# A change to a kernel

A Trainium2 kernel in raw Bass. Each change is traced through the code before it is run; then its result is given, and at the end why.

## The inputs

From the reference program:

~~~python
kernel_name = 'mk_conv_preact_d4_conv_nhwc256_r4_08f536'
~~~

The reference program's inputs, by name, type and shape:

~~~text
x: float32 [8, 16, 16, 64]
L0_conv_weight: float32 [144, 16, 16]
L0_conv_bias: float32 [16, 16]
L0_conv_gamma: float32 [16]
L0_conv_beta: float32 [16]
L0_conv_alpha: float32 [1]
L1_conv_Wq: float32 [64, 64]
L1_conv_Wk: float32 [64, 64]
L1_conv_Wv: float32 [64, 64]
L1_conv_w_lr: float32 [64]
L1_conv_w_forget: float32 [64]
L1_conv_w_eta: float32 [64]
L1_conv_w1_0: float32 [64, 128]
L1_conv_w2_0: float32 [128, 64]
L1_conv_w1_1: float32 [64, 128]
L1_conv_w2_1: float32 [128, 64]
L2_conv_W_qkv: float32 [192, 64]
L3_conv_in_w: float32 [64, 192]
L3_conv_in_b: float32 [192]
L3_conv_out_w: float32 [64, 64]
L3_conv_out_b: float32 [64]
L3_conv_gamma: float32 [64]
L3_conv_beta: float32 [64]
~~~

## The kernel

This version passes the check below. Parts that the changes do not touch are left out, as marked.

~~~python
from contextlib import ExitStack
import numpy as np
import concourse.bass as bass
from concourse import mybir
F32 = mybir.dt.float32
BF16 = mybir.dt.bfloat16
ALU = mybir.AluOpType
ACT = mybir.ActivationFunctionType
AX_X = mybir.AxisListType.X
B, H, W, C = 8, 16, 16, 64
BH, J = 2, 4
HW = H * W
POS = J * HW
NT = 2 * POS
P = 128
E1 = 128
NS = H
TOK = B * W
# ... lines 19 to 21 left out
BANK = 512
GEPS = 1e-5
GC = 0.044715
GS = float(np.sqrt(2.0 / np.pi))
# ... lines 26 to 39 stand in the diff
    return at
NCONST = _const_layout()
# ... lines 42 to 44 left out
    for name, width in (("conv_bias", 2), ("conv_gamma", 2), ("conv_beta", 2), ("conv_alpha", 1), ("wk", P), ("wv", P),
                        ("wq", P), ("gates", 6), ("mats_e", 3 * C), ("w1_0", E1), ("attn_q", P),
                        ("attn_k", P), ("attn_v", P), ("scan_w", 3 * P), ("scan_b", 3), ("out_w", P), ("out_b", 1),
                        ("ln_gamma", 1), ("ln_beta", 1)):
# ... lines 49 to 52 left out
def conv_attn_scan_kernel(nc, xs_d, band_d, const_d, param_d, out_d):
    ctx = ExitStack()
    with ctx:
        def sb(name, shape):
            return ctx.enter_context(nc.sbuf_tensor(name, shape, F32))
        sems = {}
        def sem(name):
            if name not in sems:
                sems[name] = ctx.enter_context(nc.semaphore(name))
            return sems[name]
        ps = ctx.enter_context(nc.psum_tensor("ps", [P, 8, BANK], F32))
# ... lines 64 to 66 left out
        def cst(name, rows=P):
            a, b = CONST_COLS[name]
            return const[0:rows, a:b]
        def par(name):
            a, b = PARAM_COLS[name]
            return param[:, a:b]
        ident = cst("ident")
# ... lines 74 to 87 left out
        conv_cols, mem_cols, att_cols = carve(arena_conv), carve(arena_mem), carve(arena_att)
# ... lines 89 to 92 left out
        inv512 = sb("inv512", [P, P])
        gst = sb("gst", [P, 4, 256])
        xpad = conv_cols(2, B, C + 2)
# ... lines 96 to 106 left out
        nsm = sb("nsm", [P, 8, J])
        kraw = sb("kraw", [P, POS])
# ... lines 109 to 119 stand in the diff
        eta_e = sb("eta_e", [P, NS * 8])
# ... lines 121 to 160 stand in the diff
        w10m = sb("w10m", [P, E1])
        w11m = sb("w11m", [P, E1])
# ... lines 163 to 171 left out
        rs = att_cols(P)
        attx = (qraw, qt)
# ... lines 174 to 179 stand in the diff
        mem_again, att_again, conv_again = carve(arena_mem), carve(arena_att), carve(arena_conv)
        lam = mem_again(B * ROW)
# ... lines 182 to 186 left out
        fb = conv_again(HW * (B + 1))
# ... lines 188 to 194 stand in the diff
        og = uf
# ... lines 196 to 226 left out
        def _(pool):
# ... lines 228 to 277 stand in the diff
            separators(lam, H)
# ... lines 279 to 294 left out
            def both_along_h(n):
                cols = slice(2 * n * ROW, 2 * (n + 1) * ROW)
# ... lines 297 to 310 left out
        def _(act):
# ... lines 312 to 320 left out
            for m in range(2):
                act.activation(relu_p[:, m, :], ps[:, m, :], ACT.Relu, bias=csm[:, 5, m:m + 1],
                               scale=csm[:, 4, m:m + 1]).then_inc(sem("relu"), 1)
                act.activation(relu_n[:, m, :], ps[:, m, :], ACT.Relu, bias=csm[:, 7, m:m + 1],
                               scale=csm[:, 6, m:m + 1]).then_inc(sem("relu"), 1)
            act.wait_ge(sem("x1_tp"), 1)
            for n in (1, 0):
                if n == 0:
                    act.wait_ge(sem("bn_part"), 2)
                act.activation(xc[:, n * BANK:(n + 1) * BANK], ps[:, 2 + n, :], ACT.Copy).then_inc(sem("x1_ready"), 1)
            act.wait_ge(sem("nvar"), 1)
            act.activation(nsm[:, 2, :], nsm[:, 1, :], ACT.Sqrt, bias=cst("eps")).then_inc(sem("nstd"), 1)
            act.preload_act_table_set("gelu_apprx_tanh_and_others")
            act.wait_ge(sem("gate_done"), 1)
            act.activation(gates[:, :], psf[0:6, 0:POS], ACT.Tanh, scale=0.5).then_inc(sem("gate_sig"), 1)
            act.wait_ge(sem("kq_done"), 1)
            act.activation(sq[:, :, :], ps[:, 2:4, :], ACT.Square).then_inc(sem("kq_sq"), 1)
            act.preload_act_table_set("sqrt_and_others")
            act.activation(kraw[:, :], psf[:, 2 * BANK:4 * BANK], ACT.Copy).then_inc(sem("kraw"), 1)
            act.wait_ge(sem("kq_sum"), 1)
# ... lines 341 to 390 stand in the diff
                for n in range(4):
                    act.wait_ge(sem("zf_done"), 4 * i + n + 1)
                    act.activation(uf[:, n * BANK:(n + 1) * BANK], ps[:, UP_BANKS[i][n], :], ACT.Gelu_apprx_tanh).then_inc(sem("uf_ready"), 1)
                if i == 0:
                    act.wait_ge(sem("wm_tp"), 2)
                    act.activation(w11m[:, :], ps[:, 6, 0:E1], ACT.Copy).then_inc(sem("wm_ready"), 1)
            act.wait_ge(sem("nvar"), 2)
            act.activation(nsm[:, 2, :], nsm[:, 1, :], ACT.Sqrt, bias=cst("eps")).then_inc(sem("nstd"), 1)
            act.wait_ge(sem("pool_set"), POOL_SET["kv"])
            act.wait_ge(sem("aqkv_done"), 3)
            act.activation(vpad[:, :, 3:3 + H, 3:3 + W], bhw(psf[:, 4 * BANK:6 * BANK], J), ACT.Copy).then_inc(sem("av_ready"), 1)
            dph_scale = float((C // NHD) ** -0.5)
            for half, (first, end) in enumerate(EXP_PARTS):
                act.wait_ge(sem("sub_ready"), half + 1)
                act.activation(ex[:, first * P:end * P], att[:, first:end, :].rearrange("p k n -> p (k n)"), ACT.Exp,
                               scale=dph_scale).then_inc(sem("exp_done"), 1)
# ... lines 407 to 419 left out
            act.wait_ge(sem("pool_set"), POOL_SET["scan"])
# ... lines 421 to 453 left out
        def _(dve):
            linked = [0]
            def link(ins):
                linked[0] += 1
                ins.then_inc(sem("dve_link"), 1)
                dve.wait_ge(sem("dve_link"), linked[0])
# ... lines 460 to 468 left out
            dve.wait_ge(sem("pool_set"), POOL_SET["xpad"])
# ... lines 470 to 505 left out
            def group_norm(n):
# ... lines 507 to 529 left out
                dve.tensor_tensor(nsm[:, 1, :], nsm[:, 1, :], nsm[:, 3, :], ALU.subtract).then_inc(sem("nvar"), 1)
                dve.wait_ge(sem("nstd"), n + 1)
                link(dve.reciprocal(nsm[:, 5, :], nsm[:, 2, :]))
                for j in range(J):
# ... lines 534 to 544 stand in the diff
               .then_inc(sem("vals"), 1)
            dve.wait_ge(sem("kq_norm"), 1)
            link(dve.tensor_scalar(k_inv[:, :], k_inv[:, :], 1e-12, None, ALU.max))
# ... lines 548 to 554 stand in the diff
                s = slice(64 * b2, 64 * b2 + 64)
                last = dve.tensor_tensor(kbd[:, :].rearrange("p (t j g w) -> p g t j w", t=NS, j=J, g=BH)[s, b2],
                                         kraw[s, :].rearrange("p (j t w) -> p t j w", j=J, t=NS),
                                         psf[s, 2 * BANK:4 * BANK].rearrange("p (j t w) -> p t j w", j=J, t=NS), ALU.mult)
            last.then_inc(sem("kbd_ready"), 1)
            dve.wait_ge(sem("coef_ps"), 1)
            for i, buf in ((0, eta_e), (1, keep_e)):
                dve.tensor_copy(buf[:, :].rearrange("p (t j g) -> p g j t", t=NS, j=J),
                                ps[:, 1, 128 * i:128 * i + 128].rearrange("p (g j t) -> p g j t", g=BH, j=J))
# ... lines 564 to 649 stand in the diff
            dve.wait_ge(sem("w11_new"), NS + 1)
            dve.wait_ge(sem("w20_new"), NS + 1)
# ... lines 652 to 660 stand in the diff
            dve.tensor_tensor(hf[:, :], psf[:, 4 * BANK:6 * BANK], qt[:, :], ALU.add).then_inc(sem("hf_ready"), 1)
            dve.wait_ge(sem("hf_ready"), 1)
            link(dve.tensor_tensor(xh[:, :], xc[:, :], hf[:, :], ALU.add))
# ... lines 664 to 666 left out
            dve.tensor_scalar(wout[0:C, :], par("out_w")[0:C, 0:C], par("ln_gamma")[0:C], None, ALU.mult).then_inc(sem("wout"), 1)
            dve.wait_ge(sem("pool_set"), POOL_SET["kv"] - 1)
            dve.wait_ge(sem("aqkv_done"), 1)
            dve.tensor_copy(kpad[:, :, 3:3 + H, 3:3 + W], bhw(psf[:, 2 * BANK:4 * BANK], J)).then_inc(sem("ak_ready"), 1)
# ... lines 671 to 725 left out
            dve.tensor_copy(cm[:, 0:C], cst("center"))
# ... lines 727 to 774 left out
        def _(pe):
# ... lines 776 to 778 left out
            pe.wait_ge(sem("pool_set"), POOL_SET["zero"])
            keep_warm(0, 7)
            pe.wait_ge(sem("pool_set"), POOL_SET["inv512"])
# ... lines 782 to 838 left out
            def turn_all(at, src):
                for i in range(2 * J):
                    mm = pe.transpose(psf[:, at * BANK + i * P:at * BANK + (i + 1) * P], src[:, i * P:(i + 1) * P], ident)
# ... lines 842 to 844 left out
            project(6, par("wv"), xn).then_inc(sem("v_done"), 1)
# ... lines 846 to 856 left out
            for j in range(J):
                mm = pe.matmul(ps[:, 1, 384:384 + NS], cst("tok_sel", 6)[:, j * P:(j + 1) * P], vals[:, j * NS:(j + 1) * NS],
                               start=(j == 0), stop=(j == J - 1))
            mm.then_inc(sem("coef_ps"), 1)
            pe.wait_ge(sem("kq_sq"), 2)
            pe.wait_ge(sem("kq_norm"), 1)
            square_sums(2 * J * BH).then_inc(sem("kq_sum"), 1)
# ... lines 864 to 965 stand in the diff
            pe.wait_ge(sem("q_spread"), 1)
# ... lines 967 to 969 left out
            def up(w, src, i):
                for n in range(4):
                    bh, half = n // 2, n % 2
# ... lines 973 to 976 left out
            def down(w, bank, i):
                for n in range(4):
                    bh, half = n // 2, n % 2
                    pe.wait_ge(sem("uf_ready"), 4 * i + n + 1)
                    mm = pe.matmul(ps[64 * bh:64 * bh + 64, bank + half, :], w, uf[:, n * BANK:(n + 1) * BANK], start=True, stop=True)
# ... lines 982 to 987 stand in the diff
            down(wme[:, 0, :], 4, 0)
# ... lines 989 to 997 left out
            project(2, par("attn_k"), xn, 1).then_inc(sem("aqkv_done"), 1)
            project(0, par("attn_q"), xn).then_inc(sem("aqkv_done"), 1)
            project(4, par("attn_v"), xn).then_inc(sem("aqkv_done"), 1)
            for n in range(NK):
# ... lines 1002 to 1004 left out
                for half in range(2):
                    for i in range(J):
                        mm = pe.matmul(psf[32 * i:32 * i + 32, 2 * BANK + n * P:2 * BANK + (n + 1) * P],
# ... lines 1008 to 1081 left out
            for q in range(2):
                for b in range(B):
                    i = q * B + b
                    mm = pe.matmul(psf[:, i * P:(i + 1) * P], tot[:, (2 * b + q) * P:(2 * b + q + 1) * P], cm[:, :], start=True, stop=True)
                    if b % 4 == 3:
                        mm.then_inc(sem("out_mm"), 1)
def _constants():
    c = np.zeros((P, NCONST), np.float32)
    def put(name, value):
        a, b = CONST_COLS[name]
        v = np.asarray(value, np.float32).reshape(-1, b - a)
# ... lines 1093 to 1100 stand in the diff
    put("dup64", i[:, None] % 64 == i[None] % 64)
    ch = 2 * (i // 4) + i % 2
# ... lines 1103 to 1109 stand in the diff
        half[3 * b2 + 2, 0, b2] = 1
        half[3 * b2 + 1, 1, b2] = 1
        for j in range(J):
            tok[3 * b2, j, j, b2] = 1
# ... lines 1114 to 1119 left out
    for half in range(2):
# ... lines 1121 to 1141 left out
    def put(name, value):
        a, b = PARAM_COLS[name]
        blk[:, a:b] = np.asarray(value).reshape(P, b - a)
    def rows16(v):
        return np.repeat(np.asarray(v).reshape(2, 8), 16, axis=1).T
# ... lines 1147 to 1178 left out
~~~

## The check

Each version is built for the chip and then run in the instruction-level simulator with its race detector on. The run must end, and the outputs must be finite and agree with the reference within bounds. A version can fail by a data race, a semaphore race, a deadlock, NaN or inf, wrong values, a read of memory that it has not written, or a refusal by the build. The simulator fills memory that was never written with NaN and refuses most reads of bytes that still belong to an earlier tile. The race detector takes semaphore waits and drains, with what follows from them, as order. Queue order serves between TensorE's matmuls and transposes, except in the row-tile case below; on another engine it does not order a compute instruction's write after an earlier compute instruction's read, whatever the distance. It also counts as data races, when nothing orders them, two engines on one PSUM bank and 32-partition quadrant, reads included; two matmuls from different row tiles of one tiling mode into one bank and quadrant; and two Pool instructions in which different Q7 cores both read or both write the same 16 partitions, the cores being counted from each operand's start partition. A wait on an engine's compute instruction covers its earlier compute instructions. Most reads of SBUF or PSUM bytes last written under another tensor's name are refused, padding included.

## Change 1, to the kernel above

~~~diff
--- before.py
+++ after.py
@@ -26,14 +26,15 @@
 EXP_PARTS = ((0, 4), (4, NK))
 NORM_BANK = (7, 7, 5)
 UP_BANKS = ((0, 1, 3, 7), (0, 1, 2, 3))
-POOL_SET = {"zero": 1, "inv512": 2, "xpad": 3, "bd": 10, "kv": 12, "scan": 16}
+POOL_SET = {"zero": 1, "inv512": 2, "xpad": 3, "bd": 5, "kv": 7, "scan": 11}
+MOMENTUM = ((0, BANK // 2), (0, 0), (2, BANK // 2), (2, 0))
 GRAD_SCALE = 2.0 / (W * C)
 MAX_LR = 0.1
 CONST_COLS = {}
 def _const_layout():
     at = 0
-    for name, width in (("ident", P), ("twice", P), ("own_half", P), ("pair_half", P), ("sum16", P), ("ones64", P), ("dup64", P),
-                        ("center", C), ("center_t", P), ("block_j", J), ("half_sel", 2 * P), ("tok_sel", J * P), ("gate_scale", 2),
+    for name, width in (("ident", P), ("pair_half", P), ("sum16", P), ("ones64", P), ("dup64", P),
+                        ("center", C), ("center_t", P), ("half_sel", 2 * P), ("tok_sel", J * P), ("gate_scale", 2),
                         ("eps", 1), ("head_sum", 2 * 32)):
         CONST_COLS[name] = (at, at + width)
         at += width
@@ -109,11 +110,11 @@
         qraw = sb("qraw", [P, POS])
         nrm = sb("nrm", [P, POS])
         qt = sb("qt", [P, POS])
-        kbd = sb("kbd", [P, NS * TOK])
-        vbd = sb("vbd", [P, NS * TOK])
+        k_all = sb("kbd", [P, (NS + 1) * TOK])
+        kbd = k_all[:, 0:NS * TOK]
+        k_now = sb("k_now", [P, P])
+        v_neg = sb("v_neg", [P, NS * TOK])
         silu_ex = sb("silu_ex", [P, NT])
-        k_now = sb("k_now", [P, P])
-        k_tok = sb("k_tok", [P, P])
         gates = sb("gates", [6, POS])
         gsum = sb("gsum", [6, J * NS])
         vals = sb("vals", [6, J * NS])
@@ -121,40 +122,33 @@
         keep_e = sb("keep_e", [P, NS * 8])
         eta_d = sb("eta_d", [P, NS * J])
         keep_d = sb("keep_d", [P, NS * J])
-        keep_now = sb("keep_now", [P, 12])
         lrn = sb("lrn", [P, NS])
-        lrh = sb("lrh", [P, NS])
         we = mem_cols(3, 8 * C)
         w10 = mem_cols(J * E1)
         wd = mem_cols(3, J * E1)
         qe = mem_cols(3, 8 * C)
         q10 = mem_cols(J * E1)
+        tok_lr = mem_cols(4, P)
+        tok_raw = mem_cols(4, P)
+        dz0_tok = mem_cols(P)
+        dh_tok = mem_cols(P)
+        mem_cols(BANK + 2 * P)
         zero = sb("zero", [P, BANK])
         zero_bf = zero[:, 0:BANK // 2].bitcast(BF16)
         act_u = sb("act_u", [P, 2, P])
         z_sq = sb("z_sq", [P, 2, P])
-        z_cp = sb("z_cp", [P, 2, P])
         z_y = sb("z_y", [P, 2, P])
-        z_t = sb("z_t", [P, 2, P])
-        z_t2 = sb("z_t2", [P, 2, P])
-        z_s1 = sb("z_s1", [P, 2, P])
-        z_s2 = sb("z_s2", [P, 2, P])
         z_g = sb("z_g", [P, 2, P])
+        z_e = sb("z_e", [P, 2, P])
+        z_f = sb("z_f", [P, 2, P])
+        z_p = sb("z_p", [P, 2, P])
+        z_t0 = sb("z_t0", [P, 2, P])
         h1bd = sb("h1bd", [P, P])
-        h1mv = sb("h1mv", [P, P])
-        h1_tok = sb("h1_tok", [P, P])
-        spread_now = sb("spread_now", [P, J])
         k_inv = sb("k_inv", [P, 2 * J * BH])
         q_inv = sb("q_inv", [P, 2 * J * BH])
         rbd = sb("rbd", [P, P])
         dhbd = sb("dhbd", [P, P])
         dz1 = sb("dz1", [P, P])
-        u_tok = sb("u_tok", [P, 2, P])
-        dz_tok = sb("dz_tok", [P, 3, P])
-        k_fbd = mem_cols(BANK)
-        h1_fbd = mem_cols(BANK)
-        r_fbd = mem_cols(BANK)
-        dh_fbd = mem_cols(BANK)
         wme = sb("wme", [P, 3, C])
         wms = sb("wms", [P, 3, C])
         w11s = sb("w11s", [P, 2, C])
@@ -174,6 +168,12 @@
         ex = silu_ex[:, 0:NK * P]
         acc = hf
         prod = (prod2[:, 0], prod2[:, 1], uf[:, 0:POS], uf[:, POS:2 * POS])
+        def momentum(m, pairs=slice(0, 2)):
+            bank, col = MOMENTUM[m]
+            return ps[:, bank + pairs.start:bank + pairs.stop, col:col + BANK // 2]
+        def two_banks(buf):
+            return buf.rearrange("p (b n) -> p b n", b=2)
+        th1 = ps[:, 4, P:2 * P]
         def acc_half(i):
             return slice(i * POS // 2, (i + 1) * POS // 2)
         ROW = W * (H + 1)
@@ -188,7 +188,7 @@
         rb = sb("rb", [P, HW * (B + 1)])
         tot = conv_again(NT)
         xrow = mem_again(2, J, P)
-        sig_i = vbd
+        sig_i = v_neg
         silu = silu_ex
         rest = kbd
         forget_neg = sb("forget_neg", [P, 1])
@@ -228,50 +228,42 @@
             pool.memset(zero[:, :], 0.0).then_inc(sem("pool_set"), 1)
             pool.memset(inv512[:, :], 1.0 / 512.0).then_inc(sem("pool_set"), 1)
             pool.memset(xpad[:, :, :, :], 0.0).then_inc(sem("pool_set"), 1)
-            pool.memset(kbd[:, :], 0.0).then_inc(sem("pool_set"), 1)
-            pool.memset(vbd[:, :], 0.0).then_inc(sem("pool_set"), 1)
-            pool.memset(h1bd[:, :], 0.0).then_inc(sem("pool_set"), 1)
-            pool.memset(rbd[:, :], 0.0).then_inc(sem("pool_set"), 1)
-            pool.memset(dhbd[:, :], 0.0).then_inc(sem("pool_set"), 1)
-            pool.memset(r_fbd[:, :], 0.0).then_inc(sem("pool_set"), 1)
-            pool.memset(u_tok[:, 1, :], 0.0).then_inc(sem("pool_set"), 1)
+            pool.memset(k_all[:, :], 0.0).then_inc(sem("pool_set"), 1)
+            pool.memset(v_neg[:, :], 0.0).then_inc(sem("pool_set"), 1)
             pool.memset(kpad[:, :, :, :], 0.0).then_inc(sem("pool_set"), 1)
             pool.memset(vpad[:, :, :, :], 0.0).then_inc(sem("pool_set"), 1)
             pool.wait_ge(sem("const_in"), 16)
             pool.wait_ge(sem("coef_ready"), 1)
             with pool.Fori(0, NS) as t:
-                pool.wait_ge(sem("g10"), t + 1)
-                pool.wait_ge(sem("coef_ready"), 1)
-                pool.tensor_copy(k_now[:, :], kbd[:, bass.ts(t, P)]).then_inc(sem("k_now"), 1)
-                pool.tensor_copy(keep_now[:, 0:8], keep_e[:, bass.ts(t, 8)]).then_inc(sem("keep_now"), 1)
-                pool.tensor_copy(keep_now[:, 8:12], keep_d[:, bass.ts(t, J)]).then_inc(sem("keep_now"), 1)
-                pool.tensor_tensor(spread_now[:, :], cst("block_j"), lrh[:, bass.ds(t, 1)].broadcast_to([P, J]),
-                                   ALU.mult).then_inc(sem("keep_now"), 1)
-                pool.wait_ge(sem("keep_now"), 3 * t + 3)
-                def kept_part(m, new, done):
+                def kept_part(m, new):
                     pool.wait_ge(sem(new), t + 1)
                     pool.tensor_tensor(qe[:, m, :].rearrange("p (b d) -> p b d", b=8),
                                        we[:, m, :].rearrange("p (b d) -> p b d", b=8),
-                                       keep_now[:, 0:8].unsqueeze(2).broadcast_to([P, 8, C]),
-                                       ALU.mult).then_inc(sem(done), 1)
-                kept_part(1, "w11_new", "q_11")
-                kept_part(0, "w20_new", "q_20")
-                pool.wait_ge(sem("h1_ready"), t + 1)
-                pool.wait_ge(sem("v_ready"), 2)
-                pool.tensor_tensor(h1mv[:, :], h1bd[:, :], vbd[:, bass.ts(t, P)], ALU.subtract).then_inc(sem("h1mv"), 1)
-                pool.wait_ge(sem("k_tok"), t + 1)
-                pool.tensor_tensor(k_fbd[:, :].rearrange("p (j n) -> p j n", j=J),
-                                   k_tok[:, :].unsqueeze(1).broadcast_to([P, J, P]),
-                                   spread_now[:, :].unsqueeze(2).broadcast_to([P, J, P]), ALU.mult).then_inc(sem("k_fbd"), 1)
-                kept_part(2, "w21_new", "q_21")
-                pool.wait_ge(sem("w10_new"), t + 1)
+                                       keep_e[:, bass.ts(t, 8)].unsqueeze(2).broadcast_to([P, 8, C]),
+                                       ALU.mult).then_inc(sem("kept_" + new), 1)
+                def slope_factor(i, squared, ready, done):
+                    pool.wait_ge(sem(squared), t + 1)
+                    pool.tensor_scalar(z_e[:, i, :], z_sq[:, i, :], 6.0 * GC * GS, 2.0 * GS, ALU.mult, ALU.add).then_inc(sem("pool_link"), 1)
+                    pool.wait_ge(sem(ready), t + 1)
+                    pool.wait_ge(sem("pool_link"), 5 * t + 3 * i + 1)
+                    pool.tensor_tensor(z_f[:, i, :], z_e[:, i, :], act_u[:, i, :], ALU.mult).then_inc(sem("pool_link"), 1)
+                    pool.wait_ge(sem("pool_link"), 5 * t + 3 * i + 2)
+                    pool.tensor_scalar(z_g[:, i, :], z_f[:, i, :], -1.0, None, ALU.add).then_inc(sem(done), 1)
+                kept_part(1, "w11_new")
+                pool.wait_ge(sem("w10_new"), 2 * t + 2)
                 pool.tensor_tensor(q10[:, :].rearrange("p (j e) -> p j e", j=J), w10[:, :].rearrange("p (j e) -> p j e", j=J),
-                                   keep_now[:, 8:12].unsqueeze(2).broadcast_to([P, J, E1]),
-                                   ALU.mult).then_inc(sem("q_10"), 1)
-                pool.wait_ge(sem("h1_tok"), t + 1)
-                pool.tensor_tensor(h1_fbd[:, :].rearrange("p (j n) -> p j n", j=J),
-                                   h1_tok[:, :].unsqueeze(1).broadcast_to([P, J, P]),
-                                   spread_now[:, :].unsqueeze(2).broadcast_to([P, J, P]), ALU.mult).then_inc(sem("h1_fbd"), 1)
+                                   keep_d[:, bass.ts(t, J)].unsqueeze(2).broadcast_to([P, J, E1]),
+                                   ALU.mult).then_inc(sem("kept_w10_new"), 1)
+                slope_factor(0, "z0_sq", "u0_ready", "factor0")
+                pool.wait_ge(sem("tanh0"), t + 1)
+                pool.tensor_scalar(z_t0[:, 1, :], z_t0[:, 0, :], -1.0, None, ALU.add).then_inc(sem("pool_link"), 1)
+                pool.wait_ge(sem("factor0"), t + 1)
+                pool.wait_ge(sem("pool_link"), 5 * t + 3)
+                pool.tensor_tensor(z_p[:, 0, :], z_t0[:, 1, :], z_g[:, 0, :], ALU.mult).then_inc(sem("slope0"), 1)
+                pool.wait_ge(sem("slope0"), t + 1)
+                slope_factor(1, "z1_sq", "u1_ready", "factor1")
+                kept_part(0, "w20_new")
+                kept_part(2, "w21_new")
             def separators(buf, length):
                 pool.memset(buf[:, :].rearrange("p (n s) -> p n s", s=length + 1)[:, :, 0], 0.0).then_inc(sem("pool_set"), 1)
             pool.wait_ge(sem("hf_done"), 2)
@@ -341,50 +333,50 @@
             act.activation(k_inv[:, :], ps[:, 0, 0:2 * J * BH], ACT.Sqrt).then_inc(sem("kq_norm"), 1)
             act.wait_ge(sem("kq_done"), 2)
             act.activation(sq[:, :, :], ps[:, 4:6, :], ACT.Square).then_inc(sem("kq_sq"), 1)
-            act.wait_ge(sem("pool_set"), POOL_SET["bd"] - 2)
+            act.wait_ge(sem("pool_set"), POOL_SET["bd"])
             act.wait_ge(sem("v_done"), 1)
             for b2 in range(BH):
-                act.activation(vbd[:, :].rearrange("p (t j g w) -> p g t j w", t=NS, j=J, g=BH)[64 * b2:64 * b2 + 64, b2],
+                act.activation(v_neg[:, :].rearrange("p (t j g w) -> p g t j w", t=NS, j=J, g=BH)[64 * b2:64 * b2 + 64, b2],
                                psf[64 * b2:64 * b2 + 64, 6 * BANK:8 * BANK].rearrange("p (j t w) -> p t j w", j=J, t=NS),
-                               ACT.Copy).then_inc(sem("v_ready"), 1)
+                               ACT.Copy, scale=-1.0).then_inc(sem("v_ready"), 1)
             act.activation(qraw[:, :], psf[:, 4 * BANK:6 * BANK], ACT.Copy).then_inc(sem("qraw"), 1)
             act.wait_ge(sem("kq_sum"), 2)
             act.activation(q_inv[:, :], ps[:, 0, 2 * J * BH:4 * J * BH], ACT.Sqrt).then_inc(sem("kq_norm"), 1)
             act.preload_act_table_set("gelu_apprx_tanh_and_others")
+            act.wait_ge(sem("kbd_ready"), 1)
+            act.activation(k_now[:, :], k_all[:, 0:P], ACT.Copy).then_inc(sem("k_now"), 1)
             with act.Fori(0, NS) as t:
-                def hidden(i, done, ready, kept):
+                def hidden(i, done, ready, squared):
                     act.wait_ge(sem(done), t + 1)
                     act.activation(act_u[:, i, :], ps[:, 4, P * i:P * i + P], ACT.Gelu_apprx_tanh).then_inc(sem(ready), 1)
-                    act.activation(z_sq[:, i, :], ps[:, 4, P * i:P * i + P], ACT.Square)
-                    act.activation(z_cp[:, i, :], ps[:, 4, P * i:P * i + P], ACT.Copy).then_inc(sem(kept), 1)
-                def tanh(i, y, th):
+                    act.activation(z_sq[:, i, :], ps[:, 4, P * i:P * i + P], ACT.Square).then_inc(sem(squared), 1)
+                def tanh(i, out, y, th):
                     act.wait_ge(sem(y), t + 1)
-                    act.activation(z_t[:, i, :], z_y[:, i, :], ACT.Tanh, scale=GS * GC).then_inc(sem(th), 1)
-                def tanh_sq(i, th, t2):
-                    act.wait_ge(sem(th), t + 1)
-                    act.activation(z_t2[:, i, :], z_t[:, i, :], ACT.Square).then_inc(sem(t2), 1)
-                def turned(m, bank, tp, cp):
+                    act.activation(out, z_y[:, i, :], ACT.Tanh, scale=GS * GC).then_inc(sem(th), 1)
+                def turned(m, tp, cp, scale=1.0):
                     act.wait_ge(sem(tp), t + 1)
-                    act.activation(wd[:, m, :], ps[:, bank, :], ACT.Copy).then_inc(sem(cp), 1)
-                def token_rows(out, bank, col, tp, done):
-                    act.wait_ge(sem(tp), t + 1)
-                    act.activation(out, ps[:, bank, col:col + P], ACT.Copy).then_inc(sem(done), 1)
-                hidden(0, "z0_done", "u0_ready", "z0_kept")
-                turned(1, 7, "w11_tp", "w11_d")
-                token_rows(k_tok[:, :], 6, 0, "k_tp", "k_tok")
-                token_rows(u_tok[:, 0, :], 7, P, "u0_tp", "u0_tok")
-                tanh(0, "y0", "tanh0")
-                tanh_sq(0, "tanh0", "t2_0")
-                hidden(1, "z1_done", "u1_ready", "z1_kept")
-                turned(2, 6, "w21_tp", "w21_d")
-                token_rows(h1_tok[:, :], 7, 0, "h1_tp", "h1_tok")
-                tanh(1, "y1", "tanh1")
-                tanh_sq(1, "tanh1", "t2_1")
-                token_rows(u_tok[:, 1, :], 7, P, "u1_tp", "u1_tok")
-                turned(0, 6, "w20_tp", "w20_d")
-                act.wait_ge(sem("dz1_tp"), t + 1)
-                act.activation(dz_tok[:, 1:3, :], ps[:, 6, 2 * P:4 * P].rearrange("p (s n) -> p s n", s=2), ACT.Copy)\
-                   .then_inc(sem("dz1_tok"), 1)
+                    act.activation(wd[:, m, :], ps[:, 6, :], ACT.Copy, scale=scale).then_inc(sem(cp), 1)
+                def evicted(out, bank, col, done, ready):
+                    act.wait_ge(sem(done), t + 1)
+                    act.activation(out, ps[:, bank, col:col + P], ACT.Copy).then_inc(sem(ready), 1)
+                hidden(0, "z0_done", "u0_ready", "z0_sq")
+                turned(1, "w11_tp", "w11_d")
+                tanh(0, z_t0[:, 0, :], "y0", "tanh0")
+                evicted(h1bd[:, :], 5, 0, "h1_ps", "h1_ready")
+                turned(2, "w21_tp", "w21_d", -0.5)
+                hidden(1, "z1_done", "u1_ready", "z1_sq")
+                evicted(rbd[:, :], 5, P, "h2_ps", "r_ready")
+                tanh(1, th1, "y1", "tanh1")
+                act.wait_ge(sem("lr_tp"), t + 1)
+                act.activation(tok_lr[:, :, :], ps[:, 7, :].rearrange("p (s n) -> p s n", s=4), ACT.Copy,
+                               scale=lrn[:, bass.ds(t, 1)]).then_inc(sem("tok_lr"), 1)
+                turned(0, "w20_tp", "w20_d", -0.5)
+                evicted(dhbd[:, :], 4, 3 * P, "dh1_ps", "dh1_ready")
+                act.wait_ge(sem("raw_tp"), t + 1)
+                act.activation(tok_raw[:, 0:3, :], ps[:, 7, 0:3 * P].rearrange("p (s n) -> p s n", s=3), ACT.Copy)\
+                   .then_inc(sem("tok_raw"), 1)
+                evicted(dh_tok[:, :], 6, 0, "dh1_tp", "dh_tok")
+                act.activation(k_now[:, :], k_all[:, bass.ds(t * P + P, P)], ACT.Copy).then_inc(sem("k_now"), 1)
             act.wait_ge(sem("wm_tp"), 1)
             act.activation(w10m[:, :], ps[:, 6, 0:E1], ACT.Copy, scale=1.0 / B).then_inc(sem("wm_ready"), 1)
             for i in range(2):
@@ -534,11 +526,11 @@
                     dve.tensor_scalar(xn[:, j * HW:(j + 1) * HW], xc[:, j * HW:(j + 1) * HW], nsm[:, 0, j:j + 1],
                                       nsm[:, 5, j:j + 1], ALU.subtract, ALU.mult).then_inc(sem("xn_ready"), 1)
             group_norm(0)
-            for m, new, buf in ((0, "w20_new", we), (1, "w11_new", we), (2, "q_21", qe)):
-                dve.tensor_copy(buf[:, m, :].rearrange("p (b d) -> p b d", b=8),
-                                par("mats_e")[:, m * C:(m + 1) * C].unsqueeze(1).broadcast_to([P, 8, C])).then_inc(sem(new), 1)
-            dve.tensor_copy(w10[:, :].rearrange("p (j e) -> p j e", j=J), par("w1_0").unsqueeze(1).broadcast_to([P, J, E1]))\
-               .then_inc(sem("w10_new"), 1)
+            for m, new in ((1, "w11_new"), (0, "w20_new"), (2, "w21_new")):
+                dve.tensor_copy(qe[:, m, :].rearrange("p (b d) -> p b d", b=8),
+                                par("mats_e")[:, m * C:(m + 1) * C].unsqueeze(1).broadcast_to([P, 8, C])).then_inc(sem("kept_" + new), 1)
+            dve.tensor_copy(q10[:, :].rearrange("p (j e) -> p j e", j=J), par("w1_0").unsqueeze(1).broadcast_to([P, J, E1]))\
+               .then_inc(sem("kept_w10_new"), 1)
             dve.wait_ge(sem("gate_sig"), 1)
             link(dve.tensor_reduce(gsum[:, :], gates[:, :].rearrange("p (n w) -> p n w", w=W), AX_X, ALU.add))
             dve.tensor_scalar(vals[:, :], gsum[:, :], cst("gate_scale", 6)[:, 0:1], cst("gate_scale", 6)[:, 1:2], ALU.mult, ALU.add)\
@@ -548,7 +540,7 @@
             link(dve.reciprocal(k_inv[:, :], k_inv[:, :]))
             dve.tensor_copy(nrm[:, :].rearrange("p (n c) -> p n c", c=C),
                             k_inv[:, :].unsqueeze(2).broadcast_to([P, 2 * J * BH, C])).then_inc(sem("k_spread"), 1)
-            dve.wait_ge(sem("pool_set"), POOL_SET["bd"] - 2)
+            dve.wait_ge(sem("pool_set"), POOL_SET["bd"])
             dve.wait_ge(sem("kraw"), 1)
             dve.wait_ge(sem("inv_tp"), 1)
             for b2 in range(BH):
@@ -564,86 +556,64 @@
             for i, buf in ((0, eta_d), (1, keep_d)):
                 dve.tensor_copy(buf[:, :].rearrange("p (t j) -> p j t", t=NS),
                                 ps[:, 1, 256 + 64 * i:320 + 64 * i].rearrange("p (j t) -> p j t", j=J))
-            dve.tensor_copy(lrn[:, :], ps[:, 1, 384:384 + NS])
-            dve.tensor_scalar(lrh[:, :], ps[:, 1, 384:384 + NS], 0.5, None, ALU.mult).then_inc(sem("coef_ready"), 1)
+            dve.tensor_copy(lrn[:, :], ps[:, 1, 384:384 + NS]).then_inc(sem("coef_ready"), 1)
             dve.wait_ge(sem("kq_norm"), 2)
             link(dve.tensor_scalar(q_inv[:, :], q_inv[:, :], 1e-12, None, ALU.max))
             link(dve.reciprocal(q_inv[:, :], q_inv[:, :]))
             dve.tensor_copy(hf[:, :].rearrange("p (n c) -> p n c", c=C),
                             q_inv[:, :].unsqueeze(2).broadcast_to([P, 2 * J * BH, C])).then_inc(sem("q_spread"), 1)
-            dve.wait_ge(sem("m_zero"), 3)
-            dve.wait_ge(sem("g10"), 1)
             dve.wait_ge(sem("coef_ready"), 1)
+            for grad in ("g10", "g21", "g11", "g20"):
+                dve.wait_ge(sem(grad), 1)
+            def updated(m, new, grad, count):
+                dve.wait_ge(sem(grad), count)
+                dve.wait_ge(sem("kept_" + new), count)
+                dve.tensor_tensor(two_banks(we[:, m, :]), momentum(m), two_banks(qe[:, m, :]), ALU.add).then_inc(sem(new), 1)
+            def updated_w10(half, count):
+                dve.wait_ge(sem("g10"), count)
+                dve.wait_ge(sem("kept_w10_new"), count)
+                cols = slice(half * BANK // 2, (half + 1) * BANK // 2)
+                dve.tensor_tensor(w10[:, cols], momentum(3, slice(half, half + 1)), q10[:, cols], ALU.add).then_inc(sem("w10_new"), 1)
             with dve.Fori(0, NS) as t:
                 def mom_scale(m):
+                    v = momentum(m)
                     if m < 3:
-                        v = ps[:, m, :].rearrange("p (b d) -> p b d", b=8)
-                        dve.tensor_tensor(v, v, eta_e[:, bass.ts(t, 8)].unsqueeze(2).broadcast_to([P, 8, C]), ALU.mult)\
-                           .then_inc(sem("scaled"), 1)
+                        v = v.rearrange("p b (i d) -> p b i d", d=C)
+                        eta = eta_e[:, bass.ts(t, 8)].rearrange("p (b i) -> p b i", b=2).unsqueeze(3).broadcast_to([P, 2, 4, C])
                     else:
-                        v = ps[:, 3, :].rearrange("p (j e) -> p j e", j=J)
-                        dve.tensor_tensor(v, v, eta_d[:, bass.ts(t, J)].unsqueeze(2).broadcast_to([P, J, E1]), ALU.mult)\
-                           .then_inc(sem("scaled"), 1)
-                def arg(i, kept, y):
-                    dve.wait_ge(sem(kept), t + 1)
-                    dve.scalar_tensor_tensor(z_y[:, i, :], z_sq[:, i, :], 1.0 / GC, z_cp[:, i, :], ALU.add, ALU.mult)\
+                        v = v.rearrange("p b (i e) -> p b i e", e=E1)
+                        eta = eta_d[:, bass.ts(t, J)].rearrange("p (b i) -> p b i", b=2).unsqueeze(3).broadcast_to([P, 2, 2, E1])
+                    dve.tensor_tensor(v, v, eta, ALU.mult).then_inc(sem("scaled"), 1)
+                def arg(i, squared, y):
+                    dve.wait_ge(sem(squared), t + 1)
+                    dve.scalar_tensor_tensor(z_y[:, i, :], z_sq[:, i, :], 1.0 / GC, ps[:, 4, P * i:P * i + P], ALU.add, ALU.mult)\
                        .then_inc(sem(y), 1)
-                def slope_1(i, t2):
-                    dve.wait_ge(sem(t2), t + 1)
-                    dve.scalar_tensor_tensor(z_s1[:, i, :], z_t2[:, i, :], -1.0, z_cp[:, i, :], ALU.add, ALU.mult).then_inc(sem("slope"), 1)
-                def slope_2(i):
-                    dve.wait_ge(sem("slope"), 6 * t + 3 * i + 1)
-                    dve.scalar_tensor_tensor(z_s2[:, i, :], z_sq[:, i, :], 1.0 / (3.0 * GC), z_s1[:, i, :], ALU.add, ALU.mult)\
-                       .then_inc(sem("slope"), 1)
-                def slope_3(i):
-                    dve.wait_ge(sem("slope"), 6 * t + 3 * i + 2)
-                    dve.scalar_tensor_tensor(z_g[:, i, :], z_s2[:, i, :], -3.0 * GC * GS, z_t[:, i, :], ALU.mult, ALU.add)\
-                       .then_inc(sem("slope"), 1)
-                def by_pair(out, col, tp, done, scale):
-                    dve.wait_ge(sem(tp), t + 1)
-                    dve.scalar_tensor_tensor(out[:, :].rearrange("p (j n) -> p j n", j=J),
-                                             ps[:, 7, col:col + P].unsqueeze(1).broadcast_to([P, J, P]), scale,
-                                             cst("block_j").unsqueeze(2).broadcast_to([P, J, P]), ALU.mult, ALU.mult)\
-                       .then_inc(sem(done), 1)
-                def updated(m, grad, q, done):
-                    dve.wait_ge(sem(grad), t + (1 if m < 3 else 2))
-                    dve.wait_ge(sem(q), t + 1)
-                    if m < 3:
-                        dve.tensor_tensor(we[:, m, :], ps[:, m, :], qe[:, m, :], ALU.add).then_inc(sem(done), 1)
-                    else:
-                        dve.tensor_tensor(w10[:, :], ps[:, 3, :], q10[:, :], ALU.add).then_inc(sem(done), 1)
+                updated(1, "w11_new", "g11", t + 1)
+                updated_w10(0, t + 1)
+                updated_w10(1, t + 1)
+                updated(0, "w20_new", "g20", t + 1)
+                arg(0, "z0_sq", "y0")
+                updated(2, "w21_new", "g21", t + 1)
                 mom_scale(1)
-                dve.wait_ge(sem("h1_ps"), t + 1)
-                dve.tensor_tensor(h1bd[:, :], ps[:, 5, 0:P], cst("own_half"), ALU.mult).then_inc(sem("h1_ready"), 1)
-                arg(0, "z0_kept", "y0")
-                updated(2, "g21", "q_21", "w21_new")
                 mom_scale(2)
-                slope_1(0, "t2_0")
-                arg(1, "z1_kept", "y1")
-                slope_2(0)
-                slope_3(0)
-                dve.wait_ge(sem("h2_ps"), t + 1)
-                dve.tensor_tensor(rbd[:, :], ps[:, 5, P:2 * P], cst("own_half"), ALU.mult).then_inc(sem("r_ready"), 1)
-                slope_1(1, "t2_1")
-                slope_2(1)
-                slope_3(1)
-                dve.wait_ge(sem("slope"), 6 * t + 6)
+                arg(1, "z1_sq", "y1")
+                mom_scale(3)
+                dve.wait_ge(sem("factor1"), t + 1)
+                dve.wait_ge(sem("tanh1"), t + 1)
+                dve.scalar_tensor_tensor(z_p[:, 1, :], th1, -1.0, z_g[:, 1, :], ALU.add, ALU.mult).then_inc(sem("slope1"), 1)
+                dve.wait_ge(sem("slope1"), t + 1)
                 dve.wait_ge(sem("du1_done"), t + 1)
-                dve.scalar_tensor_tensor(dz1[:, :], z_g[:, 1, :], 1.0, ps[:, 4, 2 * P:3 * P], ALU.add, ALU.mult).then_inc(sem("dz1_ready"), 1)
-                by_pair(r_fbd, 2 * P, "r_tp", "r_fbd", lrn[:, bass.ds(t, 1)])
-                dve.wait_ge(sem("dh1_ps"), t + 1)
-                dve.scalar_tensor_tensor(dhbd[:, :], ps[:, 5, 2 * P:3 * P], 0.5, cst("own_half"), ALU.mult, ALU.mult)\
-                   .then_inc(sem("dh1_ready"), 1)
-                mom_scale(3)
-                dve.wait_ge(sem("dz1_tok"), t + 1)
+                dve.scalar_tensor_tensor(dz1[:, :], z_p[:, 1, :], -2.0, ps[:, 5, 2 * P:3 * P], ALU.add, ALU.mult).then_inc(sem("dz1_ready"), 1)
+                mom_scale(0)
+                dve.wait_ge(sem("tok_raw"), t + 1)
                 dve.wait_ge(sem("du0_done"), t + 1)
-                dve.scalar_tensor_tensor(dz_tok[:, 0, :], dz_tok[:, 2, :], 1.0, ps[:, 4, 3 * P:4 * P], ALU.add, ALU.mult)\
+                dve.scalar_tensor_tensor(dz0_tok[:, :], tok_raw[:, 2, :], -2.0, ps[:, 5, 3 * P:4 * P], ALU.add, ALU.mult)\
                    .then_inc(sem("dz0_ready"), 1)
-                by_pair(dh_fbd, 3 * P, "dh1_tp", "dh_fbd", lrn[:, bass.ds(t, 1)])
-                mom_scale(0)
-                updated(3, "g10", "q_10", "w10_new")
-                updated(1, "g11", "q_11", "w11_new")
-                updated(0, "g20", "q_20", "w20_new")
+            updated(1, "w11_new", "g11", NS + 1)
+            updated_w10(0, NS + 1)
+            updated_w10(1, NS + 1)
+            updated(0, "w20_new", "g20", NS + 1)
+            updated(2, "w21_new", "g21", NS + 1)
             dve.wait_ge(sem("qraw"), 1)
             dve.wait_ge(sem("inv_tp"), 2)
             dve.tensor_tensor(qt[:, :], qraw[:, :], psf[:, 4 * BANK:6 * BANK], ALU.mult).then_inc(sem("qt_ready"), 1)
@@ -652,9 +622,7 @@
             link(dve.tensor_reduce(wms[:, 0:2, :], we[:, 0:2, :].rearrange("p m (b d) -> p m d b", b=8), AX_X, ALU.add))
             dve.tensor_scalar(w11s[:, :, :], wms[:, 1, :].unsqueeze(1).broadcast_to([P, 2, C]), 1.0 / B, None, ALU.mult)
             dve.tensor_scalar(wme[:, 0, :], wms[:, 0, :], 1.0 / B, None, ALU.mult).then_inc(sem("wm_sum"), 1)
-            dve.wait_ge(sem("g21"), NS + 1)
-            dve.wait_ge(sem("q_21"), NS + 1)
-            link(dve.tensor_tensor(we[:, 2, :], ps[:, 2, :], qe[:, 2, :], ALU.add))
+            dve.wait_ge(sem("w21_new"), NS + 1)
             link(dve.tensor_reduce(wms[:, 2, :], we[:, 2, :].rearrange("p (b d) -> p d b", b=8), AX_X, ALU.add))
             dve.tensor_scalar(wme[:, 2, :], wms[:, 2, :], 1.0 / B, None, ALU.mult).then_inc(sem("wm_sum"), 1)
             dve.wait_ge(sem("hf_done"), 1)
@@ -864,102 +832,117 @@
             pe.wait_ge(sem("v_ready"), 2)
             keep_warm(6, 2)
             pe.wait_ge(sem("kbd_ready"), 1)
-            for m in (2, 3, 0, 1):
-                if m == 0:
+            for bank, grad in ((2, "g10"), (3, "g21"), (0, "g11"), (1, "g20")):
+                if bank == 0:
                     pe.wait_ge(sem("kq_norm"), 2)
                     pe.wait_ge(sem("coef_ready"), 1)
-                pe.matmul(ps[:, m, :], zero_bf[:, 0:P], zero_bf[:, :], start=True, stop=True)\
-                  .then_inc(sem("m_zero" if m < 3 else "g10"), 1)
+                pe.matmul(ps[:, bank, :], zero_bf[:, 0:P], zero_bf[:, :], start=True, stop=True).then_inc(sem(grad), 1)
             pe.wait_ge(sem("v_ready"), 2)
             pe.wait_ge(sem("qraw"), 1)
             pe.wait_ge(sem("pool_set"), POOL_SET["bd"])
             with pe.Fori(0, NS) as t:
-                def per_pair(bank, col, w, x, start=True):
+                def by_halves(bank, col, w, x, pairs=range(J)):
+                    for j in pairs:
+                        for h in range(2):
+                            mm = pe.matmul(ps[64 * h:64 * h + 64, bank, col + 32 * j:col + 32 * j + 32],
+                                           w[:, P * j + 64 * h:P * j + 64 * h + 64], x[:, 32 * j:32 * j + 32], start=True, stop=True)
+                    return mm
+                def by_image(bank, col, w, x):
                     for j in range(J):
-                        mm = pe.matmul(ps[:, bank, col + 32 * j:col + 32 * j + 32], w[:, P * j:P * j + P],
-                                       x[:, 32 * j:32 * j + 32], start=start, stop=True, skip_group_check=not start)
+                        for g in range(BH):
+                            n = 32 * j + W * g
+                            mm = pe.matmul(ps[64 * g:64 * g + 64, bank, col + n:col + n + W], w[:, P * j + 64 * g:P * j + 64 * g + 64],
+                                           x[:, n:n + W], start=False, stop=True, skip_group_check=True)
                     return mm
-                def begin(col, scale, x):
-                    pe.matmul(ps[:, 5, col:col + P], cst(scale), x, start=True, stop=False, skip_group_check=True)
+                def begin(bank, col, x):
+                    pe.matmul(ps[:, bank, col:col + P], ident, x, start=True, stop=False, skip_group_check=True)
                 def turn(bank, col, x):
                     return pe.transpose(ps[:, bank, col:col + P], x, ident)
-                def turn_weights(bank, m):
+                def turn_weights(m):
                     for j in range(J):
-                        mm = turn(bank, P * j, we[:, m, P * j:P * j + P])
+                        mm = turn(6, P * j, we[:, m, P * j:P * j + P])
                     return mm
-                def gradient(m, left, right, half):
-                    cols = slice(half * BANK // 2, (half + 1) * BANK // 2)
-                    return pe.matmul(ps[:, m, cols], left, right[:, cols], start=False, stop=False, skip_group_check=True)
-                pe.wait_ge(sem("w10_new"), t + 1)
-                for j in range(J):
-                    mm = pe.matmul(ps[:, 4, 32 * j:32 * j + 32], w10[:, P * j:P * j + P], kbd[:, bass.ds(t * P + 32 * j, 32)],
-                                   start=True, stop=True)
-                mm.then_inc(sem("z0_done"), 1)
+                def gradient(m, j, left, right):
+                    bank, col = MOMENTUM[m]
+                    col += P * (j % 2)
+                    return pe.matmul(ps[:, bank + j // 2, col:col + P], left[32 * j:32 * j + 32, :], right[32 * j:32 * j + 32, :],
+                                     start=False, stop=False, skip_group_check=True)
+                def whole_array(bank):
+                    pe.matmul(ps[:, bank, 0:16], zero_bf[:, 0:P], zero_bf[:, 0:16], start=False, stop=False, skip_group_check=True)
+                pe.wait_ge(sem("k_now"), t + 1)
+                pe.wait_ge(sem("w10_new"), 2 * t + 1)
+                by_halves(4, 0, w10, k_now, (0, 1))
+                pe.wait_ge(sem("w10_new"), 2 * t + 2)
+                by_halves(4, 0, w10, k_now, (2, 3)).then_inc(sem("z0_done"), 1)
                 pe.wait_ge(sem("w11_new"), t + 1)
-                turn_weights(7, 1).then_inc(sem("w11_tp"), 1)
-                begin(0, "ident", kbd[:, bass.ts(t, P)])
+                turn_weights(1).then_inc(sem("w11_tp"), 1)
+                begin(5, 0, k_now[:, :])
+                turn(7, 3 * P, k_now[:, :])
                 pe.wait_ge(sem("w20_new"), t + 1)
                 pe.wait_ge(sem("u0_ready"), t + 1)
-                per_pair(5, 0, we[:, 0, :], act_u[:, 0, :], start=False).then_inc(sem("h1_ps"), 1)
-                pe.wait_ge(sem("k_now"), t + 1)
-                turn(6, 0, k_now[:, :]).then_inc(sem("k_tp"), 1)
-                gradient(2, u_tok[:, 1, :], r_fbd, 1).then_inc(sem("g21"), 1)
+                by_image(5, 0, we[:, 0, :], act_u[:, 0, :]).then_inc(sem("h1_ps"), 1)
+                turn(7, 0, act_u[:, 0, :])
                 pe.wait_ge(sem("w11_d"), t + 1)
-                turn(7, P, act_u[:, 0, :]).then_inc(sem("u0_tp"), 1)
-                pe.wait_ge(sem("z0_kept"), t + 1)
+                pe.wait_ge(sem("w21_new"), t + 1)
+                turn_weights(2).then_inc(sem("w21_tp"), 1)
+                pe.wait_ge(sem("y0"), t + 1)
                 pe.wait_ge(sem("h1_ready"), t + 1)
-                per_pair(4, P, wd[:, 1, :], h1bd).then_inc(sem("z1_done"), 1)
-                pe.wait_ge(sem("u0_tok"), t + 1)
-                turn(7, 0, h1bd[:, :]).then_inc(sem("h1_tp"), 1)
-                pe.wait_ge(sem("k_tok"), t + 1)
-                pe.wait_ge(sem("w21_new"), t + 1)
-                turn_weights(6, 2).then_inc(sem("w21_tp"), 1)
-                pe.wait_ge(sem("h1mv"), t + 1)
-                begin(P, "ident", h1mv[:, :])
+                by_halves(4, P, wd[:, 1, :], h1bd).then_inc(sem("z1_done"), 1)
+                turn(7, P, h1bd[:, :])
+                begin(5, P, v_neg[:, bass.ts(t, P)])
+                pe.matmul(ps[:, 5, P:2 * P], ident, h1bd[:, :], start=False, stop=False, skip_group_check=True)
                 pe.wait_ge(sem("u1_ready"), t + 1)
-                per_pair(5, P, we[:, 2, :], act_u[:, 1, :], start=False).then_inc(sem("h2_ps"), 1)
-                pe.wait_ge(sem("h1_tok"), t + 1)
-                turn(7, P, act_u[:, 1, :]).then_inc(sem("u1_tp"), 1)
+                by_image(5, P, we[:, 2, :], act_u[:, 1, :]).then_inc(sem("h2_ps"), 1)
                 pe.wait_ge(sem("w21_d"), t + 1)
-                turn_weights(6, 0).then_inc(sem("w20_tp"), 1)
-                pe.wait_ge(sem("z1_kept"), t + 1)
+                turn_weights(0).then_inc(sem("w20_tp"), 1)
                 pe.wait_ge(sem("r_ready"), t + 1)
-                per_pair(4, 2 * P, wd[:, 2, :], rbd).then_inc(sem("du1_done"), 1)
-                pe.wait_ge(sem("u1_tok"), t + 1)
-                turn(7, 2 * P, rbd[:, :]).then_inc(sem("r_tp"), 1)
-                begin(2 * P, "twice", rbd[:, :])
+                by_halves(5, 2 * P, wd[:, 2, :], rbd).then_inc(sem("du1_done"), 1)
+                turn(7, 2 * P, rbd[:, :]).then_inc(sem("lr_tp"), 1)
+                pe.wait_ge(sem("slope1"), t + 1)
+                begin(4, 3 * P, rbd[:, :])
                 pe.wait_ge(sem("dz1_ready"), t + 1)
-                per_pair(5, 2 * P, we[:, 1, :], dz1, start=False).then_inc(sem("dh1_ps"), 1)
+                by_image(4, 3 * P, we[:, 1, :], dz1).then_inc(sem("dh1_ps"), 1)
+                pe.wait_ge(sem("tok_lr"), t + 1)
+                turn(7, 0, act_u[:, 1, :])
+                turn(7, P, dz1[:, :])
+                pe.wait_ge(sem("slope0"), t + 1)
+                turn(7, 2 * P, z_p[:, 0, :]).then_inc(sem("raw_tp"), 1)
                 pe.wait_ge(sem("w20_d"), t + 1)
-                turn(6, 2 * P, dz1[:, :])
-                turn(6, 3 * P, z_g[:, 0, :]).then_inc(sem("dz1_tp"), 1)
-                pe.wait_ge(sem("scaled"), 4 * t + 2)
-                pe.wait_ge(sem("r_fbd"), t + 1)
-                gradient(2, u_tok[:, 1, :], r_fbd, 0)
                 pe.wait_ge(sem("dh1_ready"), t + 1)
                 for j in range(J):
-                    mm = pe.matmul(ps[32 * j:32 * j + 32, 4, 3 * P:4 * P], dhbd[:, 32 * j:32 * j + 32], wd[:, 0, P * j:P * j + P],
+                    mm = pe.matmul(ps[32 * j:32 * j + 32, 5, 3 * P:4 * P], dhbd[:, 32 * j:32 * j + 32], wd[:, 0, P * j:P * j + P],
                                    start=True, stop=True)
                 mm.then_inc(sem("du0_done"), 1)
-                turn(7, 3 * P, dhbd[:, :]).then_inc(sem("dh1_tp"), 1)
-                pe.wait_ge(sem("dz1_tok"), t + 1)
-                pe.wait_ge(sem("h1_fbd"), t + 1)
-                gradient(1, dz_tok[:, 1, :], h1_fbd, 0)
+                turn(6, 0, dhbd[:, :]).then_inc(sem("dh1_tp"), 1)
+                u0_lr, h1_lr, r_lr, k_lr = (tok_lr[:, i, :] for i in range(4))
+                u1_raw, dz1_raw = tok_raw[:, 0, :], tok_raw[:, 1, :]
+                pe.wait_ge(sem("tok_raw"), t + 1)
+                pe.wait_ge(sem("scaled"), 4 * t + 2)
+                gradient(1, 0, dz1_raw, h1_lr)
+                gradient(1, 2, dz1_raw, h1_lr)
+                gradient(2, 1, u1_raw, r_lr)
+                gradient(2, 3, u1_raw, r_lr)
+                whole_array(0)
+                gradient(1, 1, dz1_raw, h1_lr)
+                gradient(1, 3, dz1_raw, h1_lr).then_inc(sem("g11"), 1)
+                gradient(2, 0, u1_raw, r_lr)
+                gradient(2, 2, u1_raw, r_lr).then_inc(sem("g21"), 1)
                 pe.wait_ge(sem("scaled"), 4 * t + 3)
-                pe.wait_ge(sem("k_fbd"), t + 1)
                 pe.wait_ge(sem("dz0_ready"), t + 1)
-                for j in range(J):
-                    mm = pe.matmul(ps[:, 3, P * j:P * j + P], k_fbd[:, P * j:P * j + P], dz_tok[:, 0, :], start=False, stop=False,
-                                   skip_group_check=True)
-                mm.then_inc(sem("g10"), 1)
-                gradient(1, dz_tok[:, 1, :], h1_fbd, 1).then_inc(sem("g11"), 1)
+                gradient(3, 0, k_lr, dz0_tok)
+                gradient(3, 2, k_lr, dz0_tok)
+                whole_array(2)
+                gradient(3, 1, k_lr, dz0_tok)
+                gradient(3, 3, k_lr, dz0_tok).then_inc(sem("g10"), 1)
                 pe.wait_ge(sem("scaled"), 4 * t + 4)
-                pe.wait_ge(sem("dh_fbd"), t + 1)
-                gradient(0, u_tok[:, 0, :], dh_fbd, 0)
-                gradient(0, u_tok[:, 0, :], dh_fbd, 1).then_inc(sem("g20"), 1)
-            pe.matmul(ps[:, 2, BANK // 2:], u_tok[:, 1, :], r_fbd[:, BANK // 2:], start=False, stop=False,
-                      skip_group_check=True).then_inc(sem("g21"), 1)
-            pe.wait_ge(sem("w10_new"), NS + 1)
+                pe.wait_ge(sem("dh_tok"), t + 1)
+                pe.wait_ge(sem("w11_new"), t + 2)
+                gradient(0, 0, u0_lr, dh_tok)
+                gradient(0, 2, u0_lr, dh_tok)
+                whole_array(0)
+                gradient(0, 1, u0_lr, dh_tok)
+                gradient(0, 3, u0_lr, dh_tok).then_inc(sem("g20"), 1)
+            pe.wait_ge(sem("w10_new"), 2 * NS + 2)
             for j in range(J):
                 mm = pe.matmul(ps[:, 6, 0:E1], cst("dup64"), w10[:, j * E1:(j + 1) * E1], start=(j == 0), stop=(j == J - 1))
             mm.then_inc(sem("wm_tp"), 1)
@@ -982,6 +965,7 @@
                 mm.then_inc(sem("hf_done"), 1)
             pe.wait_ge(sem("w11_new"), NS + 1)
             pe.wait_ge(sem("w20_new"), NS + 1)
+            pe.wait_ge(sem("w21_new"), NS + 1)
             up(w10m, qt, 0)
             pe.wait_ge(sem("wm_sum"), 1)
             pe.transpose(ps[:, 6, 0:E1], w11s[:, :, :].rearrange("p g d -> p (g d)"), ident).then_inc(sem("wm_tp"), 1)
@@ -1093,8 +1077,6 @@
         c[:v.shape[0], a:b] = v
     i = np.arange(P)
     put("ident", np.eye(P))
-    put("twice", 2 * np.eye(P))
-    put("own_half", i[:, None] // 64 == i[None] // W % BH)
     put("pair_half", 0.5 * (i[:, None] // 2 == i[None] // 2))
     put("sum16", (i[:, None] // 16 == i[None] // 16) / 16.0)
     put("ones64", i[:, None] // 64 == i[None] // 64)
@@ -1103,7 +1085,6 @@
     center = (ch[:, None] == np.arange(C)[None]) - 1.0 / C
     put("center", center)
     put("center_t", center.T)
-    put("block_j", i[:, None] // 32 == np.arange(J)[None])
     half = np.zeros((6, 2, BH, 64), np.float32)
     tok = np.zeros((6, J, J, BH, W), np.float32)
     for b2 in range(BH):
~~~

### Trace

1. Hunks in order.
- Constants: `POOL_SET` renumbered (bd 5, kv 7, scan 11); `MOMENTUM` places m0, m1 in banks 0-1 and m2, m3 in banks 2-3, half a bank each; three constants dropped.
- Buffers: `k_all` (NS+1 blocks), `v_neg`, `tok_lr`, `tok_raw`, `dz0_tok`, `dh_tok`, `z_e/z_f/z_p/z_t0`; `th1` lies in PSUM bank 4.
- Pool: five memsets fewer; `kept_*`, `slope_factor`, `pool_link`.
- Scalar: `v_neg`, `k_now`, new evictions from banks 4-7.
- Vector: seeds `qe`/`q10`, updates at loop head and after the loop, `arg` reads bank 4.
- Tensor: `by_halves`, `by_image`, row-tiled `gradient`, `whole_array`.
- Tail waits and host constants.

2. Pool counts. The memsets are zero 1, inv512 2, xpad 3, k_all 4, v_neg 5, kpad 6, vpad 7; scan keeps its offset of four. `arena_mem` lost 4×512 columns and gains 512+512+128+128+768 = 2048. Both agree.

3. Start of the loop and liveness. The vector seed gives each `kept_*` = 1 and the zero matmuls give each `g*` = 1. `updated(..., t+1)` at t=0 passes. Pool `kept_part` waits `new >= t+1` and brings kept to t+2, which trip t+1 needs. `w10_new` rises by two a trip: the waits 2t+1, 2t+2 and the final 2·NS+2 = 34 match 16 trips plus the tail. `pool_link` rises five a trip: +1, +2 (factor 0), +3 (`z_t0`), +4, +5 (i=1 waits 5t+4, 5t+5). PE's `pe.wait_ge(sem("w11_new"), t + 2)` needs g11 = t+2, given earlier in trip t, and `kept_w11_new` = t+2, given at the head of Pool's trip t. At t=15 the tail `updated(1, ..., NS + 1)` supplies 17. Vector must first finish trip t, whose last waits (`tok_raw`, `du0_done`) come before that PE wait. No cycle appears.

4. Bank 4 across engines. Does `arg(0)` read bank 4 together with another engine? It waits `z0_sq`, the last Scalar read; PE writes z1 after `y0`. `arg(1)` waits `z1_sq`. Scalar writes `th1` after `y1`. Vector reads `th1` after `tanh1`. PE `begin(4, 3 * P, ...)` waits `slope1`. The eviction of `dhbd` gives `dh1_ready`, which PE waits on before the next trip's `by_halves(4, 0, ...)`. Each hand-over has its wait.

5. Bank 5. `begin(5, 0, ...)` of trip t+1 follows PE's wait on `dz0_ready`, the last Vector read. Scalar evicts h1 after `h1_ps`; `begin(5, P, ...)` follows `h1_ready`. `by_halves(5, 2 * P, ...)` follows `r_ready`. The `du0` matmuls follow `dz1_ready`. Closed by those four waits.

6. Banks 6 and 7. Bank 6: `turn_weights(2)` waits `w11_d`, `turn_weights(0)` waits `w21_d`, `turn(6, 0, dhbd)` follows `w20_d`, and the next `turn_weights(1)` follows `dh_tok`. Bank 7: the second set of turns waits `tok_lr`; the next trip's turns follow the wait on `tok_raw`. Scalar rewrites `tok_lr` after `lr_tp` of t+1, a PE instruction later than the gradients that read it.

7. Momentum banks between PE and Vector. The gradients for m1 (banks 0-1) and m2 (banks 2-3) wait `scaled >= 4t+2`. `mom_scale(3)` also touches banks 2-3 and counts 4t+3. It precedes the `dz1` instruction on Vector, and PE waited `dz1_ready`, which covers it. But `mom_scale(0)` touches banks 0-1 and stands after `dz1`. Can it run with `gradient(1, 0, ...)`, which writes bank 0? The Vector order is `dz1` (increments `dz1_ready`), `mom_scale(0)`, then waits on `tok_raw` and `du0_done`, then `dz0_tok`. PE's waits before `gradient(1, 0)` are `dz1_ready`, `tok_lr`, `slope0`, `w20_d`, `dh1_ready`, `tok_raw`, `scaled >= 4t+2`. `dh1_ready` and `tok_raw` come from Scalar, whose waits (`dh1_ps`, `raw_tp`, `w20_tp`) name PE only; `slope0` comes from Pool, which waited `tanh0`, `z0_sq`, `w10_new`. None follows `mom_scale(0)`. The count 4t+4 and `dz0_ready` are waited only later. In the other direction `mom_scale(0)` waits on nothing from PE's gradients. It reads and writes `ps[:, 0:2, 256:512]` on all partitions while `gradient(1, 0)` writes `ps[:, 0, 0:128]` on all partitions. The Trainium skill's page "PSUM — Partial Sum Buffer" says two engines on one bank and quadrant collide even at disjoint columns. The pair is unordered from t=0 on.

8. Same question at the loop head. `updated(1)` of trip t+1 reads banks 0-1 after g11; PE's m0 gradients wait `w11_new >= t+2`, and `updated(0)` waits `g20`. `updated_w10` waits `g10`, the last PE write to banks 2-3. These close. While `updated(1)` runs, PE does m2 and m3 in banks 2-3 only, `whole_array(2)` included.

9. Row tiles. `gradient(m, j)` takes its operands from partitions 32j, so j names the row tile, with bank `bank + j // 2`. First group: (1,0) row 0 bank 0; (1,2) row 2 bank 1; (2,1) row 1 bank 2; (2,3) row 3 bank 3. Then `whole_array(0)`, then row 1 bank 0, row 3 bank 1, row 0 bank 2, row 2 bank 3. So each bank receives two row tiles of one tiling mode with no semaphore between; only a full-array matmul separates them. Whether that matmul orders them, the Trainium skill does not say. After g21, `gradient(3, 0)` is row 0 into bank 2 and `gradient(3, 2)` row 2 into bank 3, the same rows as their predecessors. `gradient(0, 0)`, row 0 into bank 0, follows `w11_new`, which follows g11. This stays a second, open suspicion, and it lies later than step 7.

10. Pool buffers. `z_e[:, 0]` is rewritten in trip t+1 after `z0_sq`; its read in trip t is covered by the `pool_link` wait 5t+2. `z_g[:, 0]` is covered by `slope0`. `z_g[:, 1]` is rewritten after `z1_sq` of t+1, which follows PE's wait on `slope1`. `qe[:, m]` is rewritten after `new`, the Vector instruction that read it. Scalar's rewrite of `z_sq[:, 0]` in t+1 follows PE's wait on `slope0`; that of `z_sq[:, 1]` follows `slope1`, which follows `factor1`.

11. First reads. `k_now` is written after `kbd_ready`; at t=15 it reads block 16 of `k_all`, columns 2048-2175, zeroed by the memset. The rewrite follows `dh1_tp`, later than PE's reads. `rest = kbd` remains a view of the same tensor. `we` and `w10` are written by `updated` before PE reads them. Each `scalar_tensor_tensor` has at most one PSUM input, as the PSUM page requires.

12. Operand shapes. `updated_w10` adds `w10[:, cols]` of [128, 256] to a momentum view of [128, 1, 256]; the element counts agree, and what the builder does with the ranks is not on the printed lines.

13. Weighing. No deadlock was found and the counts agree. The fault of step 7 is structural: `mom_scale(0)` and `gradient(1, ...)` share banks 0-1 with no chain of waits either way, on the first trip. The row-tile pairs of step 9 would give the same class. The forecast is a data race on PSUM bank 0 in trip 0.

Verdict before the run: it fails with a data race (chance of passing: 7 in 100).

### Result

The version failed with a data race.

~~~text
PsumBankConflict: PSUM bank conflict (core 0): PE WRITE(ps) and the earlier DVE WRITE(ps) both use PSUM bank 0, partitions 0-31, and nothing orders them: the earlier instruction is DVE instruction #81 and engine PE is only synchronized with DVE instructions through #80.
Prior Instruction I-558 : DVE TensorTensor out=[dt.float32@ps_set+256:[[4096, 128], [512, 2], [1, 256]]] in=[dt.float32@ps_set+256:[[4096, 128], [512, 2], [1, 256]], dt.float32@eta_e_set:R[DVE_tmp_540][[128, 128], [1, 8], [0, 64]]] op=AluOpType.mult  update:S[scaled]++1
Current Instruction I-1093 :  PE Matmult wait:S[scaled]>=R[PE_tmp_1090] out=[dt.float32@ps_set:[[4096, 128], [1, 128]]] in=[dt.float32@arena_mem_set+5760:[[7680, 32], [1, 128]], dt.float32@arena_mem_set+6272:[[7680, 32], [1, 128]]] start_tensor_calc=False stop_tensor_calc=False tile_size=(32, 128) tile_position=(0, 0) 
~~~

## Why change 1 failed

Another version passed the same check. Against the failing version (the hunks that bear on the fault; 4 others are left out):

~~~diff
--- before.py
+++ after.py
@@ -917,31 +920,27 @@
                 u0_lr, h1_lr, r_lr, k_lr = (tok_lr[:, i, :] for i in range(4))
                 u1_raw, dz1_raw = tok_raw[:, 0, :], tok_raw[:, 1, :]
                 pe.wait_ge(sem("tok_raw"), t + 1)
-                pe.wait_ge(sem("scaled"), 4 * t + 2)
+                pe.wait_ge(sem("scaled"), 4 * t + 4)
                 gradient(1, 0, dz1_raw, h1_lr)
                 gradient(1, 2, dz1_raw, h1_lr)
                 gradient(2, 1, u1_raw, r_lr)
-                gradient(2, 3, u1_raw, r_lr)
-                whole_array(0)
+                gradient(2, 3, u1_raw, r_lr).then_inc(sem("pe_round"), 1)
+                pe.wait_ge(sem("pe_round"), 2 * t + 1)
                 gradient(1, 1, dz1_raw, h1_lr)
                 gradient(1, 3, dz1_raw, h1_lr).then_inc(sem("g11"), 1)
                 gradient(2, 0, u1_raw, r_lr)
                 gradient(2, 2, u1_raw, r_lr).then_inc(sem("g21"), 1)
-                pe.wait_ge(sem("scaled"), 4 * t + 3)
                 pe.wait_ge(sem("dz0_ready"), t + 1)
+                pe.wait_ge(sem("dh_tok"), t + 1)
                 gradient(3, 0, k_lr, dz0_tok)
                 gradient(3, 2, k_lr, dz0_tok)
-                whole_array(2)
+                gradient(0, 1, u0_lr, dh_tok)
+                gradient(0, 3, u0_lr, dh_tok).then_inc(sem("pe_round"), 1)
+                pe.wait_ge(sem("pe_round"), 2 * t + 2)
                 gradient(3, 1, k_lr, dz0_tok)
                 gradient(3, 3, k_lr, dz0_tok).then_inc(sem("g10"), 1)
-                pe.wait_ge(sem("scaled"), 4 * t + 4)
-                pe.wait_ge(sem("dh_tok"), t + 1)
-                pe.wait_ge(sem("w11_new"), t + 2)
                 gradient(0, 0, u0_lr, dh_tok)
-                gradient(0, 2, u0_lr, dh_tok)
-                whole_array(0)
-                gradient(0, 1, u0_lr, dh_tok)
-                gradient(0, 3, u0_lr, dh_tok).then_inc(sem("g20"), 1)
+                gradient(0, 2, u0_lr, dh_tok).then_inc(sem("g20"), 1)
             pe.wait_ge(sem("w10_new"), 2 * NS + 2)
             for j in range(J):
                 mm = pe.matmul(ps[:, 6, 0:E1], cst("dup64"), w10[:, j * E1:(j + 1) * E1], start=(j == 0), stop=(j == J - 1))
~~~

`MOMENTUM` puts m0 at `(0, BANK // 2)` and m1 at `(0, 0)`, so both share banks 0-1. The prior instruction I-558 is `mom_scale(0)`: offset 256, two banks, 256 columns, updating `scaled`. The current instruction I-1093 is `gradient(1, 0, dz1_raw, h1_lr)`, writing bank 0, columns 0-127, with tile position (0, 0).

Vector runs `mom_scale` in the order 1, 2, 3, 0, so `mom_scale(0)` gives count 4t+4. PE waits only `scaled >= 4 * t + 2`. The latest Vector instruction that its waits cover is the one that gives `dz1_ready`, just before `mom_scale(0)`, which fits "#81" against "through #80".

The rule comes from the Trainium skill's page "PSUM — Partial Sum Buffer": two engines on one bank and quadrant collide even at disjoint columns. The message agrees with it.

In the kernel before the change each momentum owned a whole bank, `ps[:, m, :]`, so the staged waits guarded separate banks: 4t+2 banks 1 and 2, 4t+3 bank 3, and 4t+4 bank 0.

The repair raises the first wait to `pe.wait_ge(sem("scaled"), 4 * t + 4)`. That is a real cure: all four scalings finish before any gradient starts. By that page a chip would be harmed whenever the two overlap: status 1004, and the colliding VectorE write mostly dropped (not run).

The trace in hindsight. Step 7 decided it: it named `mom_scale(0)` and `gradient(1, 0, ...)` in bank 0, listed PE's waits, and found 4t+4 waited only later. Step 12 misnames an operand: `updated_w10` adds `q10[:, cols]` to the momentum view and writes the sum to `w10[:, cols]`; both slices are [128, 256], so its doubt about the ranks stands. 

Step 12's doubt is settled: the build accepted the ranks in `updated_w10`. Step 9's doubt is not settled, since the run stopped earlier. The passing version does not have those pairs: it drops `whole_array` and separates the row tiles with `pe_round` waits. Step 2's scan count and arena total rested partly on left-out lines.

To carry over. When accumulators that each owned a PSUM bank are packed two to a bank, recheck every wait per bank: a matmul into one half and a VectorE instruction that touches the other half in the same quadrant must also be ordered, one after the other.
